# Moving one attention dequant unit off the Pool lead path, and two layernorm high-half copies plus one prep evacuation to new places on Scalar and Vector

A Trainium2 kernel in raw Bass, reviewed for correctness before it was run.

## The reference

~~~python
import numpy as np
import jax
import jax.numpy as jnp
def _softmax(x, axis=-1):
    return jax.nn.softmax(x, axis=axis)
def _gelu(x):
    return jax.nn.gelu(x, approximate=True)
def _silu(x):
    return jax.nn.silu(x)
def _sigmoid(x):
    return jax.nn.sigmoid(x)
def _layernorm(x, axis=-1, eps=1e-05):
    m = jnp.mean(x, axis=axis, keepdims=True)
    v = jnp.var(x, axis=axis, keepdims=True)
    return (x - m) / jnp.sqrt(v + eps)
def _scatter_add(tgt, idx, src, axis=0):
    return tgt.at[idx].add(src)
def _segment_sum(src, seg, n):
    return jax.ops.segment_sum(src, seg, n)
kernel_name = 'mk_adaln_d1_jaxref_r8_2aa181'
def setup_inputs(seed: int=0):
    np.random.seed(seed)
    _w = jnp.asarray
    def _L0_attn_setup():
        import jax, jax.numpy as jnp
        import numpy as np
        NF4 = jnp.array([-1.0, -0.6961928009986877, -0.5250730514526367, -0.39491748809814453, -0.28444138169288635, -0.18477343022823334, -0.09105003625154495, 0.0, 0.07958029955625534, 0.16093020141124725, 0.24611230194568634, 0.33791524171829224, 0.44070982933044434, 0.5626170039176941, 0.7229568362236023, 1.0], dtype=jnp.float32)
        BLOCK = 64
        def _dequant(codes, scales):
            w = NF4[codes]
            O, I = w.shape
            w = w.reshape(O, I // BLOCK, BLOCK) * scales[:, :, None]
            return w.reshape(O, I)
        def _lin_lora(x, W, A, B):
            base = jnp.einsum('bsh,oh->bso', x, W)
            lora = jnp.einsum('bsr,or->bso', jnp.einsum('bsh,rh->bsr', x, A), B)
            return base + lora
        H, I, R, BT, S = (512, 1792, 16, 2, 256)
        key = jax.random.key(seed)
        ks = jax.random.split(key, 12)
        x = jax.random.normal(ks[0], (BT, S, H), jnp.float32)
        codes_attn = jax.random.randint(ks[1], (4, H, H), 0, 16, jnp.int32)
        scales_attn = jax.random.uniform(ks[2], (4, H, H // BLOCK), jnp.float32) * 0.02
        codes_gu = jax.random.randint(ks[3], (2, I, H), 0, 16, jnp.int32)
        scales_gu = jax.random.uniform(ks[4], (2, I, H // BLOCK), jnp.float32) * 0.02
        codes_down = jax.random.randint(ks[5], (H, I), 0, 16, jnp.int32)
        scales_down = jax.random.uniform(ks[6], (H, I // BLOCK), jnp.float32) * 0.02
        lora_A_h = jax.random.normal(ks[7], (6, R, H), jnp.float32) * 0.02
        lora_A_down = jax.random.normal(ks[8], (R, I), jnp.float32) * 0.02
        lora_B_attn = jax.random.normal(ks[9], (4, H, R), jnp.float32) * 0.02
        lora_B_gu = jax.random.normal(ks[10], (2, I, R), jnp.float32) * 0.02
        lora_B_down = jax.random.normal(ks[11], (H, R), jnp.float32) * 0.02
        return dict(x=x, codes_attn=codes_attn, scales_attn=scales_attn, codes_gu=codes_gu, scales_gu=scales_gu, codes_down=codes_down, scales_down=scales_down, lora_A_h=lora_A_h, lora_A_down=lora_A_down, lora_B_attn=lora_B_attn, lora_B_gu=lora_B_gu, lora_B_down=lora_B_down)
    _L0_attn_in = _L0_attn_setup()
    def _L0_ffn_setup():
        import jax, jax.numpy as jnp
        import numpy as np
        HD, M = (512, 1792)
        key = jax.random.key(seed)
        k_x, k_g, k_u, k_d = jax.random.split(key, 4)
        scale = 1.0 / np.sqrt(HD)
        x = jax.random.normal(k_x, (4, 256, HD), dtype=jnp.float16)
        W_gate = jax.random.normal(k_g, (M, HD), dtype=jnp.float16) * jnp.float16(scale)
        W_up = jax.random.normal(k_u, (M, HD), dtype=jnp.float16) * jnp.float16(scale)
        W_down = jax.random.normal(k_d, (HD, M), dtype=jnp.float16) * jnp.float16(1.0 / np.sqrt(M))
        return {'x': x, 'W_gate': W_gate, 'W_up': W_up, 'W_down': W_down}
    _L0_ffn_in = _L0_ffn_setup()
    _L0_c = _w((lambda *s: np.random.randn(*s).astype(np.float32) * 0.05)(8, 512))
    _L0_wmod = _w((lambda *s: np.random.randn(*s).astype(np.float32) * 0.05)(512, 6 * 512) * 512 ** (-0.5))
    _d = {'L0_attn_x': _L0_attn_in['x'], 'L0_attn_codes_attn': _L0_attn_in['codes_attn'], 'L0_attn_scales_attn': _L0_attn_in['scales_attn'], 'L0_attn_codes_gu': _L0_attn_in['codes_gu'], 'L0_attn_scales_gu': _L0_attn_in['scales_gu'], 'L0_attn_codes_down': _L0_attn_in['codes_down'], 'L0_attn_scales_down': _L0_attn_in['scales_down'], 'L0_attn_lora_A_h': _L0_attn_in['lora_A_h'], 'L0_attn_lora_A_down': _L0_attn_in['lora_A_down'], 'L0_attn_lora_B_attn': _L0_attn_in['lora_B_attn'], 'L0_attn_lora_B_gu': _L0_attn_in['lora_B_gu'], 'L0_attn_lora_B_down': _L0_attn_in['lora_B_down'], 'L0_ffn_W_gate': _L0_ffn_in['W_gate'], 'L0_ffn_W_up': _L0_ffn_in['W_up'], 'L0_ffn_W_down': _L0_ffn_in['W_down'], 'L0_c': _L0_c, 'L0_wmod': _L0_wmod}
    _x0 = _d['L0_attn_x']
    _d['L0_attn_x'] = jax.random.normal(jax.random.fold_in(jax.random.key(seed), 1), (8, 256, 512), dtype=_x0.dtype)
    del _x0
    return _d
def reference(L0_attn_x, L0_attn_codes_attn, L0_attn_scales_attn, L0_attn_codes_gu, L0_attn_scales_gu, L0_attn_codes_down, L0_attn_scales_down, L0_attn_lora_A_h, L0_attn_lora_A_down, L0_attn_lora_B_attn, L0_attn_lora_B_gu, L0_attn_lora_B_down, L0_ffn_W_gate, L0_ffn_W_up, L0_ffn_W_down, L0_c, L0_wmod):
    def _L0_attn_ref(x, codes_attn, scales_attn, codes_gu, scales_gu, codes_down, scales_down, lora_A_h, lora_A_down, lora_B_attn, lora_B_gu, lora_B_down):
        import jax, jax.numpy as jnp
        import numpy as np
        NF4 = jnp.array([-1.0, -0.6961928009986877, -0.5250730514526367, -0.39491748809814453, -0.28444138169288635, -0.18477343022823334, -0.09105003625154495, 0.0, 0.07958029955625534, 0.16093020141124725, 0.24611230194568634, 0.33791524171829224, 0.44070982933044434, 0.5626170039176941, 0.7229568362236023, 1.0], dtype=jnp.float32)
        BLOCK = 64
        def _dequant(codes, scales):
            w = NF4[codes]
            O, I = w.shape
            w = w.reshape(O, I // BLOCK, BLOCK) * scales[:, :, None]
            return w.reshape(O, I)
        def _lin_lora(x, W, A, B):
            base = jnp.einsum('bsh,oh->bso', x, W)
            lora = jnp.einsum('bsr,or->bso', jnp.einsum('bsh,rh->bsr', x, A), B)
            return base + lora
        q = _lin_lora(x, _dequant(codes_attn[0], scales_attn[0]), lora_A_h[0], lora_B_attn[0])
        k = _lin_lora(x, _dequant(codes_attn[1], scales_attn[1]), lora_A_h[1], lora_B_attn[1])
        v = _lin_lora(x, _dequant(codes_attn[2], scales_attn[2]), lora_A_h[2], lora_B_attn[2])
        attn = (q + k + v) / 3.0
        o = _lin_lora(attn, _dequant(codes_attn[3], scales_attn[3]), lora_A_h[3], lora_B_attn[3])
        x1 = x + o
        g = _lin_lora(x1, _dequant(codes_gu[0], scales_gu[0]), lora_A_h[4], lora_B_gu[0])
        u = _lin_lora(x1, _dequant(codes_gu[1], scales_gu[1]), lora_A_h[5], lora_B_gu[1])
        h = jax.nn.silu(g) * u
        d = _lin_lora(h, _dequant(codes_down, scales_down), lora_A_down, lora_B_down)
        return x1 + d
    def _L0_ffn_ref(x, W_gate, W_up, W_down):
        import jax, jax.numpy as jnp
        import numpy as np
        HD, M = (512, 1792)
        gate = jnp.einsum('bsh,mh->bsm', x, W_gate)
        up = jnp.einsum('bsh,mh->bsm', x, W_up)
        h = jax.nn.silu(gate) * up
        out = jnp.einsum('bsm,hm->bsh', h, W_down)
        return out
    x = L0_attn_x
    mod = (_silu(L0_c) @ L0_wmod).reshape(L0_c.shape[0], 6, 1, -1)
    sa, ca, ga, sb, cb, gb = (mod[:, 0], mod[:, 1], mod[:, 2], mod[:, 3], mod[:, 4], mod[:, 5])
    ga = (2 * (ga >= 0) - 1) * jnp.maximum(jnp.abs(ga), 0.25)
    gb = (2 * (gb >= 0) - 1) * jnp.maximum(jnp.abs(gb), 0.25)
    h = _layernorm(x, axis=-1) * (1 + ca) + sa
    x = x + ga * _L0_attn_ref(h, L0_attn_codes_attn, L0_attn_scales_attn, L0_attn_codes_gu, L0_attn_scales_gu, L0_attn_codes_down, L0_attn_scales_down, L0_attn_lora_A_h, L0_attn_lora_A_down, L0_attn_lora_B_attn, L0_attn_lora_B_gu, L0_attn_lora_B_down)
    h = _layernorm(x, axis=-1) * (1 + cb) + sb
    x = x + gb * _L0_ffn_ref(h, L0_ffn_W_gate, L0_ffn_W_up, L0_ffn_W_down)
    return x
_drawn_inputs = setup_inputs
def setup_inputs(seed=0):
    import zlib
    import numpy as np
    out = dict(_drawn_inputs(seed))
    spreads = {}
    factors = {'L0_attn_scales_attn': 8.0,
     'L0_attn_scales_gu': 8.0,
     'L0_attn_scales_down': 8.0,
     'L0_attn_lora_A_h': 8.0,
     'L0_attn_lora_A_down': 8.0,
     'L0_attn_lora_B_attn': 8.0,
     'L0_attn_lora_B_gu': 8.0,
     'L0_attn_lora_B_down': 8.0,
     'L0_ffn_W_gate': 8.0,
     'L0_ffn_W_up': 8.0,
     'L0_ffn_W_down': 8.0}
    for name, (base, spread) in spreads.items():
        noise = np.random.default_rng([zlib.crc32(name.encode()), seed]).standard_normal(out[name].shape)
        drawn = base * np.exp(spread * noise) if base else spread * noise
        out[name] = jnp.asarray(drawn.astype(out[name].dtype))
    for name, factor in factors.items():
        out[name] = (out[name] * factor).astype(out[name].dtype)
    return out
~~~

## The kernel before

This version passed the check below.

Parts that the change does not touch are left out, as marked.

~~~python
import concourse.bass as bass
from concourse import mybir
from contextlib import ExitStack
P = 128
NB, SEQ, H, I, R = 8, 256, 512, 1792, 16
T = NB * SEQ
KT = H // P
MT = I // P
TG, GT = 4, 512
TT = T // P
BLOCK = 64
UNIT = 12 * P
HALF = MT // 2
EPS = 1e-5
SHIFT = [-0.035814154893159866, -3.722414255142212, -0.4697154462337494, -3.2984719276428223,
         -1.0957497358322144, -2.6926143169403076, -1.9447404146194458]
OFFSET = [0.011445658281445503, 0.013174708932638168, 0.15736202895641327, 0.17014329135417938,
          0.338535875082016, 0.3751530349254608, 0.3761288821697235]
LEAD = 0.0039697647687094795
NF = len(SHIFT)
WS = 256.0
MS = 64.0
HS = 1.0 / 16.0
def adaln_kernel(nc, x, codes_attn, scales_attn, codes_gu, scales_gu, codes_down, scales_down,
# ... lines 25 to 27 left out
    ALU = mybir.AluOpType
    ACT = mybir.ActivationFunctionType
# ... lines 30 to 32 left out
    with ctx:
        def sb(name, nbytes):
            return ctx.enter_context(nc.sbuf_tensor(name, [P, nbytes // 4], f32))
        def view(region, at, dt, n):
            size = 2 if dt == f16 else 4
            v = region[:, at // 4:(at + n * size) // 4]
            return v if dt == f32 else v.bitcast(dt)
        def sem(name):
            return ctx.enter_context(nc.semaphore(name))
        HID = sb("hidden_region", HALF * 2 * T * 2)
        X1 = sb("x1_region", TT * 2 * KT * P * 2)
        Z = sb("z_region", TT * H * 4)
        WD = sb("down_weights_region", MT * 2 * H * 2)
        DQ = sb("dequant_region", 5 * UNIT * 4)
        NAT = sb("natural_region", 2 * UNIT * 2)
        WTR = sb("weights_region", 2 * 2 * 2 * H * 2)
        SR = sb("scratch_region", 8192)
        LSH = sb("lora_shared_region", (2 * H + H) * 2)
        CST = sb("constants_region", 512 + 3 * 256 + 512 + 1344 + 224)
# ... lines 52 to 61 left out
        def acts(region):
            return view(region, 0, f16, TT * 2 * KT * P).rearrange("p (t a k n) -> p t a k n", t=TT, a=2, k=KT)
        hT, x1T, h2T = acts(HID), acts(X1), acts(X1)
        z = view(Z, 0, f32, TT * H).rearrange("p (t n) -> p t n", t=TT)
        hid = view(HID, 0, f16, HALF * 2 * T).rearrange("p (m a n) -> p m a n", m=HALF, a=2)
# ... lines 67 to 69 left out
        WT = view(WTR, 0, f16, 2 * 2 * 2 * H).rearrange("p (s g a n) -> p s g a n", s=2, g=2, a=2)
# ... lines 71 to 78 left out
        xin = view(Z, 2 * UNIT * 4, f32, 4 * 2 * H).rearrange("p (s j n) -> p s j n", s=4, j=2)
        hmod1 = view(Z, 2 * UNIT * 4 + 4 * 4096, f32, 2 * H).rearrange("p (k n) -> p k n", k=KT)
        WoT = view(HID, 32768, f16, 2 * 4 * H).rearrange("p (a o n) -> p a o n", a=2, o=4)
        M1T = view(HID, 40960, f16, 4 * 2 * H).rearrange("p (k a n) -> p k a n", k=4, a=2)
# ... lines 83 to 86 left out
        sc_o = view(HID, 55104, f32, 32)
        sc_q = view(HID, 55232, f32, 96).rearrange("p (t m s) -> p t m s", t=4, m=3)
        rawA = view(HID, 0, f32, 6 * H + I)
        rawB = view(HID, 19456, f32, 48 * R).rearrange("p (t r) -> p t r", t=48)
# ... lines 91 to 107 left out
        bank = [ctx.enter_context(nc.psum_tensor(f"bank{i}", [P, 512], f32)) for i in range(8)]
# ... lines 109 to 119 left out
        wmod_in = [sem("wmod_in0"), sem("wmod_in1")]
        codes_in = [sem("codes_in0"), sem("codes_in1")]
        x_in = [sem(f"x_in{s}") for s in range(4)]
        sq_ready, lead_sq, lead_sum, lead_done, lin_done, sq_used, nat_hi, nat_lo = map(
            sem, ["sq_ready", "lead_sq", "lead_sum", "lead_done", "lin_done", "sq_used", "nat_hi", "nat_lo"])
        prep_done, prep_hi, prep_evac = map(sem, ["prep_done", "prep_hi", "prep_evac"])
        fold_done, m_hi, m_lo = map(sem, ["fold_done", "m_hi", "m_lo"])
        ln_stat, ln_var, ln_rstd, ln_xn, ln_T, ln_mod, ln_hi, ln_lo = map(
            sem, ["ln_stat", "ln_var", "ln_rstd", "ln_xn", "ln_T", "ln_mod", "ln_hi", "ln_lo"])
        x1_done, x1_hi, x1_lo = map(sem, ["x1_done", "x1_hi", "x1_lo"])
        g_done, u_done, silu_done, hid_mul, hid_hi, hid_lo = map(
# ... lines 131 to 133 left out
        ffn_in = [sem("ffn_in0"), sem("ffn_in1")]
        ffn_T, ffn_gu_out, ffn_d_out = map(sem, ["ffn_T", "ffn_gu_out", "ffn_d_out"])
        gateb_in, o_done, o_mul, out_ready = map(sem, ["gateb_in", "o_done", "o_mul", "out_ready"])
        out_dma = [sem("out_dma0"), sem("out_dma1")]
        def wait(eng, s, value):
            if isinstance(value, int) and value <= 0:
                return
            eng.wait_ge(s, value)
        Q0, J0 = 6, 8
        LEADS = 7
        def squares(q):
            if isinstance(q, int) and q <= LEADS:
                return NF * q - max(q - 1, 0)
            return NF * q - LEADS
        CODES_IN = [16, 16, 32, 32, 48, 48, 80, 80]
        block = ctx.enter_context(nc.Block())
        @block.sync
        def _(sp):
            def load_x(b):
                if b >= 4:
                    sp.wait_ge(ln_T, b - 3)
                sp.dma_start(xin[:, b % 4], x_rows[b * SEQ:(b + 1) * SEQ].rearrange("(j p) n -> p j n", p=P))\
                    .then_inc(x_in[b % 4], 16)
            def slot_free(q):
                if not isinstance(q, int):
                    sp.wait_ge(sq_used, NF * (q - 1))
                elif q >= 2:
                    sp.wait_ge(sq_ready, squares(q - 1))
                    sp.wait_ge(sq_used, NF * (q - 2) + 1)
            def load_attn(q):
                slot_free(q)
                if q == 0:
                    src = codes_attn[3, 0:3 * P].rearrange("(t p) n -> p t n", p=P)
                elif q == 1:
                    src = codes_attn[3, 3 * P:4 * P].rearrange("(t p) n -> p t n", p=P)
                else:
                    src = codes_attn[0:3, (q - 2) * P:(q - 1) * P].rearrange("m p n -> p m n")
                n = 1 if q == 1 else 3
                sp.dma_start(codesZ[:, q % 2, 0:n * H].rearrange("p (t n) -> p t n", t=n), src)\
                    .then_inc(codes_in[q % 2], 16)
            def load_mlp(m, p, codes, first):
                if first:
                    sp.wait_ge(d_done, TT)
                else:
                    slot_free(Q0 + m)
                sp.dma_start(codes[:, p, 0:2 * H].rearrange("p (g n) -> p g n", g=2),
                             codes_gu[:, bass.ds(m * P, P)].rearrange("g p n -> p g n"))\
                    .then_inc(codes_in[p], 16)
                sp.dma_start(codes[:, p, 2 * H:3 * H].rearrange("p (t n) -> p t n", t=4),
                             codes_down[:, bass.ds(m * P, P)].rearrange("(t p) n -> p t n", p=P))\
                    .then_inc(codes_in[p], 16)
            def load_wmod(n, j):
                if n >= 2:
# ... lines 187 to 224 left out
            load_x(5)
            load_mlp(0, 0, codesZ, False)
            load_mlp(1, 1, codesZ, False)
            load_x(6)
            load_x(7)
# ... lines 230 to 232 left out
            with sp.Fori(1, 4) as i:
                load_mlp(2 * i, 0, codesZ, False)
                load_mlp(2 * i + 1, 1, codesZ, False)
            load_mlp(8, 0, codesZ, False)
            load_mlp(9, 1, codesW, True)
            load_mlp(10, 0, codesW, True)
            load_mlp(11, 1, codesW, False)
            load_mlp(12, 0, codesW, False)
            load_mlp(13, 1, codesW, False)
            def load_residual(b):
                wait(sp, x2_done, 2 * b)
# ... lines 244 to 269 left out
        def _(pool):
# ... lines 271 to 278 left out
            def ln_power(c, n):
                pool.wait_ge(ln_var, c + 1)
                pool.tensor_tensor(rstd[:, 0:n], varpe[:, 0:n], minus_half[:, 0:n], ALU.pow).then_inc(ln_rstd, 1)
            def ln_low(L, b, dst, hmod):
                pool.wait_ge(ln_hi, L + 1)
                view4 = dst[:, bass.ds(2 * b, 2)].rearrange("p j a k n -> p a k j n")
                pool.tensor_tensor(view4[:, 1], hmod.rearrange("p k (j n) -> p k j n", j=2), view4[:, 0],
                                   ALU.subtract).then_inc(ln_lo, 1)
            def natural_low(q, p, n):
                pool.wait_ge(nat_hi, q + 1)
                t = n // 3 if n == UNIT else 0
                for c in range(3):
                    part = slice(c * t, (c + 1) * t) if t else slice(c * P, n if c == 2 else (c + 1) * P)
                    pool.tensor_tensor(nat[:, 1, part], acc[:, p, part], nat[:, 0, part], ALU.subtract)\
                        .then_inc(nat_lo, 1)
            def lead(q, p, scale, n):
                pool.wait_ge(lead_sq, q)
                pool.tensor_tensor(acc[:, p, 0:n], acc[:, p, 0:n], offset0.broadcast_to([P, n]), ALU.add)\
                    .then_inc(lead_sum, 1)
                pool.wait_ge(lead_sum, q)
                blocks = acc[:, p, 0:n].rearrange("p (s c) -> p s c", c=BLOCK)
                pool.tensor_tensor(blocks, blocks, scale.unsqueeze(2).broadcast_to([P, n // BLOCK, BLOCK]),
                                   ALU.mult).then_inc(lead_done, 1)
            def hidden_low(n, s, dst):
                pool.wait_ge(hid_hi, n + 1)
                pool.tensor_tensor(dst[:, 1], srow[:, s], dst[:, 0], ALU.subtract).then_inc(hid_lo, 1)
            def mlp_tile(m, p, slot, finish):
                for tg in range(TG):
                    hidden_low(4 * m + tg, tg % 2, hid[:, slot, :, tg * GT:(tg + 1) * GT])
                    if finish and tg == 0:
                        natural_low(Q0 + m + 1, 1 - p, UNIT)
            grp = slice(32, 48)
            pool.wait_ge(a_hi, 1)
            low_a(A_at[grp], rawA[grp, 0:4 * H])
            pool.wait_ge(a_ready, 1)
            pool.wait_ge(scales_ready, 1)
            lead(1, 1, sc_o[:, 24:32], H)
            pool.wait_ge(a_hi, 3)
            pool.wait_ge(lead_done, 1)
            low_a(A_gu[grp], rawA[grp, 4 * H:6 * H])
            low_a(loraM[grp, :, 256:384], rawA[grp, 6 * H:].rearrange("p (m n) -> p m n", m=MT))
            pool.wait_ge(a_ready, 3)
            natural_low(0, 0, UNIT)
            lead(2, 0, sc_q[:, 0].rearrange("p m s -> p (m s)"), UNIT)
            ln_power(0, 4)
            natural_low(1, 1, H)
            lead(3, 1, sc_q[:, 1].rearrange("p m s -> p (m s)"), UNIT)
            natural_low(2, 0, UNIT)
            lead(4, 0, sc_q[:, 2].rearrange("p m s -> p (m s)"), UNIT)
            natural_low(3, 1, UNIT)
            ln_low(0, 0, hT, hmod1)
            lead(5, 1, sc_q[:, 3].rearrange("p m s -> p (m s)"), UNIT)
            natural_low(4, 0, UNIT)
            ln_low(1, 1, hT, hmod1)
            pool.wait_ge(scales_ready, 2)
            lead(6, 0, sc_gu[:, 0], UNIT)
            natural_low(5, 1, UNIT)
            ln_power(1, 4)
            lead(7, 1, sc_gu[:, 1], UNIT)
            ln_low(2, 2, hT, hmod1)
            ln_power(2, 4)
            ln_low(3, 3, hT, hmod1)
            ln_power(3, 4)
            ln_low(4, 4, hT, hmod1)
            ln_low(5, 5, hT, hmod1)
            ln_low(6, 6, hT, hmod1)
            ln_low(7, 7, hT, hmod1)
            natural_low(Q0, 0, UNIT)
            with pool.Fori(0, 3) as i:
                mlp_tile(2 * i, 0, 2 * i, True)
# ... lines 349 to 354 left out
            mlp_tile(12, 0, 5, True)
            mlp_tile(13, 1, 6, False)
            ln_power(4, 2)
            with pool.Fori(1, NB) as b:
# ... lines 359 to 368 left out
        @block.scalar
        def _(act):
            act.wait_ge(ident_ready, 2)
            act.activation(ident, identF, ACT.Copy).then_inc(ident_ready, 1)
            act.activation(identS, identF, ACT.Copy, scale=WS * HS).then_inc(ident_ready, 1)
            act.activation(identK, identF, ACT.Copy, scale=3.0 * WS / HS).then_inc(ident_ready, 1)
            act.wait_ge(cond_in, 16)
            act.activation(crow[0:NB], crow[0:NB], ACT.Silu).then_inc(silu_c, 1)
            def square(q, p, i, codes, n):
                if isinstance(q, int) and 0 < q <= LEADS and i <= 3:
                    act.wait_ge(sq_used, NF * q + i - 3)
                elif i == 0:
                    wait(act, sq_used, NF * q)
                elif i >= 3:
                    act.wait_ge(sq_used, NF * q + i - 2)
                act.activation(sq[:, i % 3, 0:n], codes[:, p, 0:n], ACT.Square, bias=SHIFT[i], scale=0.25)\
                    .then_inc(sq_ready, 1)
            def lead_square(q, p, n):
                act.wait_ge(codes_in[p], CODES_IN[q])
                wait(act, nat_lo, 3 * (q - 1))
                act.activation(acc[:, p, 0:n], codesZ[:, p, 0:n], ACT.Square, bias=SHIFT[0], scale=0.25)\
                    .then_inc(lead_sq, 1)
            def natural_high(q, p, n):
                act.wait_ge(sq_used, NF * (q + 1))
                wait(act, prep_done, (J0 + 3 * (q - Q0)) if not isinstance(q, int) or q >= Q0
                     else [0, 3, 4, 5, 6, 7][q])
                act.activation(nat[:, 0, 0:n], acc[:, p, 0:n], ACT.Copy).then_inc(nat_hi, 1)
            def stack(g, bk, n, dst):
                act.wait_ge(lora_T, g + 1)
                act.activation(dst, bk[0:96, 0:n * 64].bitcast(f16).rearrange("p (t n) -> p t n", t=n),
                               ACT.Copy).then_inc(lora_out, 1)
            def prep_high(j, bk, dst, src=None):
                act.wait_ge(prep_done, j + 1)
                act.activation(dst, bk[:, :] if src is None else src(bk), ACT.Copy).then_inc(prep_hi, 1)
            def ln_modulate(L, b, kind, dst, hmod):
                act.wait_ge(ln_T, L + 1)
                wait(act, ln_lo, L)
                for k in range(KT):
                    last = act.activation(hmod[:, k], ln_bank[k // 2][:, (k % 2) * SEQ:(k % 2 + 1) * SEQ],
                                          ACT.Identity,
                                          scale=modT[:, bass.ds(b, 1), kind + 4 + k],
                                          bias=modT[:, bass.ds(b, 1), kind + k])
                last.then_inc(ln_mod, 1)
                act.wait_ge(ln_mod, L + 1)
                view4 = dst[:, bass.ds(2 * b, 2)].rearrange("p j a k n -> p a k j n")
                act.activation(view4[:, 0], hmod.rearrange("p k (j n) -> p k j n", j=2), ACT.Copy).then_inc(ln_hi, 1)
            def silu(n, s):
                act.wait_ge(g_done, n + 1)
                wait(act, hid_lo, n - 1)
                return act.activation(srow[:, s], gate_bank[s][:, :], ACT.Silu,
                                      scale=1.0 / WS)
            def hidden_high(n, s, dst):
                act.wait_ge(hid_mul, n + 1)
                act.activation(dst[:, 0], srow[:, s], ACT.Copy).then_inc(hid_hi, 1)
            act.wait_ge(codes_in[0], 16)
            for i in range(NF):
                square(0, 0, i, codesZ, UNIT)
                if i == 3:
                    act.wait_ge(lora_b_in, 48)
                    act.wait_ge(stack_clear, 1)
                    act.activation(Bst[:, :, 0:R], rawB[:, :, :], ACT.Copy, scale=WS).then_inc(bst_hi, 1)
                if i == 2:
                    lead_square(1, 1, H)
                if i == 5:
                    act.activation(Bst[:, :, 32:32 + R], rawB[:, :, :], ACT.Copy, scale=WS).then_inc(bst_hi, 1)
            for i in range(1, NF):
                square(1, 1, i, codesZ, H)
                if i == 2:
                    natural_high(0, 0, UNIT)
            stack(0, bank[0], 8, B_at[0:96, 0:1024].rearrange("p (t n) -> p t n", t=8))
            stack(1, bank[1], 8, B_at[0:96, 1024:2048].rearrange("p (t n) -> p t n", t=8))
            lead_square(2, 0, UNIT)
            for ot in range(4):
                p = ot % 2
                for i in range(1, NF):
                    square(2 + ot, p, i, codesZ, UNIT)
                    if ot == 0 and i < 4:
                        prep_high(i - 1, prep_bank[(i - 1) % 2], WoT[:, 0, :, (i - 1) * P:i * P],
                                  lambda bk: bk[:, :].rearrange("p (o n) -> p o n", o=4))
                    if ot == 0 and i == 3:
                        natural_high(1, 1, H)
                    if ot > 0 and i == 2:
                        natural_high(1 + ot, 1 - p, UNIT)
                    if i == 4:
                        lead_square(3 + ot, 1 - p, UNIT)
                    if i == 5 and ot > 0:
                        prep_high(3 + ot, prep_bank[1 - p], qkvS[:, 1 - p, 0])
                    elif i == 5:
                        prep_high(3, prep_bank[1], WoT[:, 0, :, 3 * P:4 * P],
                                  lambda bk: bk[:, :].rearrange("p (o n) -> p o n", o=4))
                if ot == 0:
                    stack(2, bank[6], 8, loraM[0:96, 0:8, 0:128])
                    stack(3, bank[7], 6, loraM[0:96, 8:14, 0:128])
                elif ot == 1:
                    act.wait_ge(modT_ready, 4)
                    ln_modulate(0, 0, 0, hT, hmod1)
                elif ot == 2:
                    ln_modulate(1, 1, 0, hT, hmod1)
                else:
                    stack(4, bank[6], 8, loraM[0:96, 0:8, 128:256])
                    stack(5, bank[7], 6, loraM[0:96, 8:14, 128:256])
            natural_high(5, 1, UNIT)
            square(Q0, 0, 1, codesZ, UNIT)
            square(Q0, 0, 2, codesZ, UNIT)
            stack(6, bank[6], 4, B_dn[0:96].rearrange("p (t n) -> p t n", t=4))
            prep_high(7, prep_bank[1], qkvS[:, 1, 0])
            lead_square(Q0 + 1, 1, UNIT)
            for ht in range(KT):
                act.wait_ge(fold_done, ht + 1)
                act.activation(M1T[:, ht, 0], fold_bank[ht][:, :], ACT.Copy, scale=MS / (3.0 * WS * WS))\
                    .then_inc(m_hi, 1)
            def x1_high(tg, k):
                act.wait_ge(x1_done, 4 * tg + k + 1)
                act.activation(x1T[:, 4 * tg:4 * tg + 4, 0, k], bank[k % 2][:, :].rearrange("p (t n) -> p t n", t=4),
                               ACT.Copy, scale=1.0 / MS).then_inc(x1_hi, 1)
            Q1 = Q0 + 1
            ln_modulate(2, 2, 0, hT, hmod1)
            x1_high(0, 0)
            ln_modulate(3, 3, 0, hT, hmod1)
            x1_high(0, 1)
            square(Q0, 0, 3, codesZ, UNIT)
            x1_high(0, 2)
            x1_high(0, 3)
            ln_modulate(4, 4, 0, hT, hmod1)
            x1_high(1, 0)
            square(Q0, 0, 4, codesZ, UNIT)
            square(Q0, 0, 5, codesZ, UNIT)
            x1_high(1, 1)
            ln_modulate(5, 5, 0, hT, hmod1)
            x1_high(1, 2)
            square(Q0, 0, 6, codesZ, UNIT)
            x1_high(1, 3)
            ln_modulate(6, 6, 0, hT, hmod1)
            x1_high(2, 0)
            natural_high(Q0, 0, UNIT)
            x1_high(2, 1)
            ln_modulate(7, 7, 0, hT, hmod1)
            x1_high(2, 2)
            square(Q1, 1, 1, codesZ, UNIT)
            x1_high(2, 3)
            square(Q1, 1, 2, codesZ, UNIT)
            x1_high(3, 0)
            square(Q1, 1, 3, codesZ, UNIT)
            x1_high(3, 1)
            prep_high(J0, prep_bank[0], WT[:, 0, 0, 0])
            x1_high(3, 2)
            prep_high(J0 + 1, prep_bank[1], WT[:, 0, 1, 0])
            square(Q1, 1, 4, codesZ, UNIT)
            x1_high(3, 3)
            prep_high(J0 + 2, prep_bank[0], WdT[:, 0, 0])
            square(Q1, 1, 5, codesZ, UNIT)
            square(Q1, 1, 6, codesZ, UNIT)
            def mlp_tile(m, p, slot, finish, start, codes):
                q, j = Q0 + m + 2, J0 + 3 * (m + 1)
                for tg in range(TG):
                    n, s = 4 * m + tg, tg % 2
                    silu(n, s).then_inc(silu_done, 1)
                    if start and tg > 0:
                        square(q, p, [None, 1, 2, 4][tg], codes, UNIT)
                    hidden_high(n, s, hid[:, slot, :, tg * GT:(tg + 1) * GT])
                    if tg == 0:
                        if finish:
                            natural_high(q - 1, 1 - p, UNIT)
                        if start:
                            act.wait_ge(codes_in[p], 48 + 32 * (m // 2 + 2) if isinstance(m, int)
                                        else 48 + 16 * (m - p) + 64)
                            square(q, p, 0, codes, UNIT)
                    if tg == 1 and finish:
                        prep_high(j, prep_bank[1 - p], WT[:, 1 - p, 0, 0])
                    if tg == 2:
                        if finish:
                            prep_high(j + 1, prep_bank[p], WT[:, 1 - p, 1, 0])
                        if start:
                            square(q, p, 3, codes, UNIT)
                        if finish:
                            prep_high(j + 2, prep_bank[1 - p], WdT[:, m + 1, 0])
                    if tg == 3 and start:
                        square(q, p, 5, codes, UNIT)
                        square(q, p, 6, codes, UNIT)
            act.wait_ge(gates_out, 32)
            mlp_tile(0, 0, 0, True, True, codesZ)
            mlp_tile(1, 1, 1, True, True, codesZ)
            with act.Fori(1, 3) as i:
                mlp_tile(2 * i, 0, 2 * i, True, True, codesZ)
                mlp_tile(2 * i + 1, 1, 2 * i + 1, True, True, codesZ)
            mlp_tile(6, 0, 6, True, True, codesZ)
            act.wait_ge(sq_ready, squares(Q0 + 9))
            act.wait_ge(lin_done, Q0 + 9 - LEADS)
            with act.Fori(0, NB) as b:
                for j in range(2):
                    act.wait_ge(d_done, 2 * b + j + 1)
                    act.activation(z[:, 2 * b + j], d_bank[j][:, :], ACT.Copy, scale=1.0 / (WS * HS))\
                        .then_inc(z_evac, 1)
            mlp_tile(7, 1, 0, True, True, codesW)
            with act.Fori(4, 6) as i:
                mlp_tile(2 * i, 0, 2 * i - HALF, True, True, codesW)
                mlp_tile(2 * i + 1, 1, 2 * i + 1 - HALF, True, True, codesW)
            mlp_tile(12, 0, 5, True, False, codesW)
            mlp_tile(13, 1, 6, False, False, codesW)
            def load_ffn(e, s):
                row = bass.ds(e * P, P)
# ... lines 570 to 581 left out
            with act.Fori(1, NB - 1) as b:
                ffn_out(2 * b - 2, 0, True)
                ffn_out(2 * b - 1, 1, True)
                ln_modulate(NB + b - 1, b - 1, 8, h2T, hmod2)
            ffn_out(MT - 2, 0, False)
            ffn_out(MT - 1, 1, False)
            ln_modulate(2 * NB - 2, NB - 2, 8, h2T, hmod2)
            def group(tg):
                with act.Fori(0, MT // 2) as i:
# ... lines 591 to 596 left out
            group(0)
            ln_modulate(2 * NB - 1, NB - 1, 8, h2T, hmod2)
            with act.Fori(1, TG) as tg:
                group(tg)
        @block.vector
        def _(dve):
            dve.memset(Bst[:, :, :], 0.0).then_inc(stack_clear, 1)
            K = LEAD * WS
            dve.wait_ge(scales_in, 16)
            dve.tensor_scalar(sc_o.rearrange("p (t s) -> p t s", t=4), raw_sa[:, 3], K, None, ALU.mult)
            dve.tensor_scalar(sc_q.rearrange("p t m s -> p m t s"), raw_sa[:, 0:3], K, None, ALU.mult)\
                .then_inc(scales_ready, 1)
            def linear(q, p, codes, scale, n):
                wait(dve, nat_lo, 3 * (q - 1))
                dve.scalar_tensor_tensor(acc[:, p, 0:n].rearrange("p (s c) -> p s c", c=BLOCK),
                                         codes[:, p, 0:n].rearrange("p (s c) -> p s c", c=BLOCK), -7.0,
                                         scale.unsqueeze(2).broadcast_to([P, n // BLOCK, BLOCK]),
                                         ALU.add, ALU.mult).then_inc(lin_done, 1)
                dve.wait_ge(lin_done, q + 1 if isinstance(q, int) and q == 0 else q + 1 - LEADS)
            def product(q, p, i, n):
                if i == 0 and isinstance(q, int) and 0 < q <= LEADS:
                    dve.wait_ge(lead_done, q)
                    dve.scalar_tensor_tensor(acc[:, p, 0:n], codesZ[:, p, 0:n], -7.0, acc[:, p, 0:n],
                                             ALU.add, ALU.mult).then_inc(sq_used, 1)
                    return
                lead = 1 if isinstance(q, int) and 0 < q <= LEADS else 0
                dve.wait_ge(sq_ready, squares(q) + i + 1 - lead)
                if i > 0:
                    dve.wait_ge(sq_used, NF * q + i)
                dve.scalar_tensor_tensor(acc[:, p, 0:n], sq[:, i % 3, 0:n], OFFSET[i], acc[:, p, 0:n],
                                         ALU.add, ALU.mult).then_inc(sq_used, 1)
            def prep_low(j, bk, dst, hi, src=None):
                dve.wait_ge(prep_hi, j + 1)
                dve.tensor_tensor(dst, bk[:, :] if src is None else src(bk), hi, ALU.subtract).then_inc(prep_evac, 1)
            def ln_statistics(c, tiles):
                n = len(tiles)
                for t in range(n):
                    last = dve.bn_stats(stats[:, t], tiles[t])
# ... lines 635 to 640 left out
                dve.tensor_scalar(varpe[:, 0:n], moments[:, 0:n, 1], EPS, None, ALU.add).then_inc(ln_var, 1)
            def ln_normalise(c, L, tiles, dst):
                dve.wait_ge(ln_rstd, c + 1)
                for t in range(len(tiles)):
                    last = dve.tensor_scalar(dst[t], tiles[t], moments[:, t, 0:1], rstd[:, t:t + 1],
                                             ALU.subtract, ALU.mult)
                    if t % 2:
                        last.then_inc(ln_xn, 1)
                dve.wait_ge(ln_xn, L + len(tiles) // 2)
            def x_tiles(c):
                return [xin[:, (2 * c + t // 2) % 4, t % 2] for t in range(4)]
            def ln_first(c):
                for b in (2 * c, 2 * c + 1):
                    dve.wait_ge(x_in[b % 4], 16 * (b // 4 + 1))
                ln_statistics(c, x_tiles(c))
            def mod_row(n):
                dve.wait_ge(mod_done, n + 1)
                dve.tensor_copy(rows[0:NB, n % 2], row_bank[n % 2][0:NB, :]).then_inc(row_done, 1)
            def clamp_gate(c):
                g = rows[0:NB, c]
                dve.tensor_scalar(clamp[0:NB, 0], g, 0.0, 2.0, ALU.is_ge, ALU.mult).then_inc(clamp_step, 1)
                dve.scalar_tensor_tensor(clamp[0:NB, 1], g, -1.0, g, ALU.mult, ALU.max).then_inc(clamp_step, 1)
                dve.wait_ge(clamp_step, 4 * c + 2)
                dve.tensor_scalar(clamp[0:NB, 1], clamp[0:NB, 1], 0.25, None, ALU.max).then_inc(clamp_step, 1)
                dve.wait_ge(clamp_step, 4 * c + 3)
                dve.scalar_tensor_tensor(g, clamp[0:NB, 0], -1.0, clamp[0:NB, 1], ALU.add, ALU.mult)\
# ... lines 667 to 669 left out
            dve.wait_ge(scales_ready, 1)
            dve.wait_ge(codes_in[0], CODES_IN[0])
            linear(0, 0, codesZ, sc_o[:, 0:24], UNIT)
            product(0, 0, 0, UNIT)
            dve.wait_ge(cs_T, 1)
# ... lines 675 to 686 left out
            dve.scalar_tensor_tensor(Bst[:, :, 64:64 + R], rawB[:, :, :], WS, Bst[:, :, 0:R], ALU.mult, ALU.subtract)\
                .then_inc(bst_ready, 1)
            product(0, 0, 5, UNIT)
            product(0, 0, 6, UNIT)
            for i in range(NF):
                product(1, 1, i, H)
            ln_first(0)
            for ot in range(4):
                p = ot % 2
                for i in range(NF):
                    product(2 + ot, p, i, UNIT)
                    if ot == 0 and i in (0, 1, 2):
                        prep_low(i, prep_bank[i % 2], WoT[:, 1, :, i * P:(i + 1) * P],
                                 WoT[:, 0, :, i * P:(i + 1) * P], wo_view)
                    if ot == 0 and i == 0:
                        ln_normalise(0, 0, x_tiles(0), x_tiles(0))
                    if i == 3 and ot == 0:
                        prep_low(3, prep_bank[1], WoT[:, 1, :, 3 * P:4 * P], WoT[:, 0, :, 3 * P:4 * P], wo_view)
                    elif i == 5 and ot > 0:
                        prep_low(3 + ot, prep_bank[1 - p], qkvS[:, 1 - p, 1], qkvS[:, 1 - p, 0])
                if ot == 0:
                    dve.wait_ge(mod_done, 4)
                    src = bank[3][:, 0:NB * 16].rearrange("p (g h c b) -> p h g c b", g=2, h=2, b=NB)
                    dst = modT.rearrange("p b (g h c) -> p h g c b", g=2, h=2)
                    for g in range(2):
                        dve.tensor_copy(dst[:, 0, g], src[:, 0, g]).then_inc(modT_ready, 1)
# ... lines 713 to 721 left out
            ln_first(1)
            product(Q0, 0, 0, UNIT)
            product(Q0, 0, 1, UNIT)
            prep_low(7, prep_bank[1], qkvS[:, 1, 1], qkvS[:, 1, 0])
            ln_normalise(1, 2, x_tiles(1), x_tiles(1))
# ... lines 727 to 730 left out
            def x1_low(tg, k):
                dve.wait_ge(x1_hi, 4 * tg + k + 1)
                dve.scalar_tensor_tensor(x1T[:, 4 * tg:4 * tg + 4, 1, k],
                                         bank[k % 2][:, :].rearrange("p (t n) -> p t n", t=4), 1.0 / MS,
                                         x1T[:, 4 * tg:4 * tg + 4, 0, k], ALU.mult, ALU.subtract).then_inc(x1_lo, 1)
            Q1 = Q0 + 1
            product(Q0, 0, 2, UNIT)
            ln_first(2)
            x1_low(0, 0)
            ln_normalise(2, 4, x_tiles(2), x_tiles(2))
            x1_low(0, 1)
            product(Q0, 0, 3, UNIT)
            x1_low(0, 2)
            ln_first(3)
            x1_low(0, 3)
            x1_low(1, 0)
            ln_normalise(3, 6, x_tiles(3), x_tiles(3))
            product(Q0, 0, 4, UNIT)
            x1_low(1, 1)
            product(Q0, 0, 5, UNIT)
            x1_low(1, 2)
            product(Q0, 0, 6, UNIT)
            x1_low(1, 3)
            product(Q1, 1, 0, UNIT)
# ... lines 755 to 778 left out
            def mlp_tile(m, p, finish, start, codes):
                q, j = Q0 + m + 2, J0 + 3 * (m + 1)
                for tg in range(TG):
                    hidden_mul(4 * m + tg, tg % 2, HS / WS)
                    if tg == 0 and finish:
                        product(q - 1, 1 - p, 6, UNIT)
                    if tg == 1:
                        if start:
                            dve.wait_ge(codes_in[p], 48 + 32 * (m // 2 + 2) if isinstance(m, int)
                                        else 48 + 16 * (m - p) + 64)
                            linear(q, p, codes, sc_gu[:, m + 2], UNIT)
                            product(q, p, 0, UNIT)
                        if finish:
                            prep_low(j, prep_bank[1 - p], WT[:, 1 - p, 0, 1], WT[:, 1 - p, 0, 0])
                    if tg == 2:
# ... lines 794 to 799 left out
                        if finish:
                            prep_low(j + 2, prep_bank[1 - p], WdT[:, m + 1, 1], WdT[:, m + 1, 0])
                    if tg == 3 and start:
                        for i in range(3, 6):
                            product(q, p, i, UNIT)
# ... lines 805 to 862 left out
        def _(pe):
# ... lines 864 to 921 left out
            def ln_transpose(L, src):
                pe.wait_ge(ln_xn, L + 1)
                wait(pe, ln_mod, L)
                for k in range(KT):
                    for j in range(2):
# ... lines 927 to 947 left out
            for ot in range(4):
# ... lines 949 to 962 left out
                elif ot == 2:
                    pe.wait_ge(ln_mod, 2)
                    lora_transpose(4, bank[6], 30, 8)
                    lora_transpose(5, bank[7], 38, 6)
# ... lines 967 to 969 left out
            def prep_mlp(m, p, t):
                j = J0 + 3 * m + t
                pe.wait_ge(nat_lo, 3 * (Q0 + m) + t + 1)
                lm = loraM[:, m]
                if t < 2:
# ... lines 975 to 1113 left out
_INPUTS = ["L0_attn_x", "L0_attn_codes_attn", "L0_attn_scales_attn", "L0_attn_codes_gu", "L0_attn_scales_gu",
# ... lines 1115 to 1117 left out
def kernel(**inputs):
# ... lines 1119 to 1124 left out
    for name in _INPUTS:
        a = _np.ascontiguousarray(inputs[name])
        arrays[f"in_{name}"] = a
        args.append(nc.dram_tensor(f"in_{name}", a.shape, _mybir.dt.from_np(a.dtype), kind="ExternalInput").ap())
    gates = nc.dram_tensor("gates", (2, NB, H), _mybir.dt.float32, kind="Internal").ap()
    res = nc.dram_tensor("out", (NB, SEQ, H), _mybir.dt.float32, kind="ExternalOutput").ap()
# ... lines 1131 to 1134 left out
~~~

## The change

The change rebalances the attention weight preparation across Scalar, Pool and Vector. Unit 2 no longer takes the led route (Scalar squares straight into `acc`, Pool adds the offset and scales). It goes back to the `linear` plus seven `sq` products route, with semaphore counts generalised from `LEADS` to the tuple `LED`. The fp16 high halves of the first two modulated layernorm batches move from Scalar to a new Vector helper `ln_high`. The fourth `WoT` evacuation is issued later on both engines.

~~~diff
--- before.py
+++ after.py
@@ -139,13 +139,15 @@
             if isinstance(value, int) and value <= 0:
                 return
             eng.wait_ge(s, value)
         Q0, J0 = 6, 8
-        LEADS = 7
+        LED = (1, 3, 4, 5, 6, 7)
+        def is_led(q):
+            return isinstance(q, int) and q in LED
+        def led_before(q):
+            return sum(u < q for u in LED) if isinstance(q, int) else len(LED)
         def squares(q):
-            if isinstance(q, int) and q <= LEADS:
-                return NF * q - max(q - 1, 0)
-            return NF * q - LEADS
+            return NF * q - led_before(q)
         CODES_IN = [16, 16, 32, 32, 48, 48, 80, 80]
         block = ctx.enter_context(nc.Block())
         @block.sync
         def _(sp):
@@ -291,12 +293,12 @@
                     part = slice(c * t, (c + 1) * t) if t else slice(c * P, n if c == 2 else (c + 1) * P)
                     pool.tensor_tensor(nat[:, 1, part], acc[:, p, part], nat[:, 0, part], ALU.subtract)\
                         .then_inc(nat_lo, 1)
             def lead(q, p, scale, n):
-                pool.wait_ge(lead_sq, q)
+                pool.wait_ge(lead_sq, led_before(q) + 1)
                 pool.tensor_tensor(acc[:, p, 0:n], acc[:, p, 0:n], offset0.broadcast_to([P, n]), ALU.add)\
                     .then_inc(lead_sum, 1)
-                pool.wait_ge(lead_sum, q)
+                pool.wait_ge(lead_sum, led_before(q) + 1)
                 blocks = acc[:, p, 0:n].rearrange("p (s c) -> p s c", c=BLOCK)
                 pool.tensor_tensor(blocks, blocks, scale.unsqueeze(2).broadcast_to([P, n // BLOCK, BLOCK]),
                                    ALU.mult).then_inc(lead_done, 1)
             def hidden_low(n, s, dst):
@@ -318,9 +320,8 @@
             low_a(A_gu[grp], rawA[grp, 4 * H:6 * H])
             low_a(loraM[grp, :, 256:384], rawA[grp, 6 * H:].rearrange("p (m n) -> p m n", m=MT))
             pool.wait_ge(a_ready, 3)
             natural_low(0, 0, UNIT)
-            lead(2, 0, sc_q[:, 0].rearrange("p m s -> p (m s)"), UNIT)
             ln_power(0, 4)
             natural_low(1, 1, H)
             lead(3, 1, sc_q[:, 1].rearrange("p m s -> p (m s)"), UNIT)
             natural_low(2, 0, UNIT)
@@ -374,9 +375,9 @@
             act.activation(identK, identF, ACT.Copy, scale=3.0 * WS / HS).then_inc(ident_ready, 1)
             act.wait_ge(cond_in, 16)
             act.activation(crow[0:NB], crow[0:NB], ACT.Silu).then_inc(silu_c, 1)
             def square(q, p, i, codes, n):
-                if isinstance(q, int) and 0 < q <= LEADS and i <= 3:
+                if is_led(q) and i <= 3:
                     act.wait_ge(sq_used, NF * q + i - 3)
                 elif i == 0:
                     wait(act, sq_used, NF * q)
                 elif i >= 3:
@@ -399,17 +400,19 @@
                                ACT.Copy).then_inc(lora_out, 1)
             def prep_high(j, bk, dst, src=None):
                 act.wait_ge(prep_done, j + 1)
                 act.activation(dst, bk[:, :] if src is None else src(bk), ACT.Copy).then_inc(prep_hi, 1)
-            def ln_modulate(L, b, kind, dst, hmod):
+            def ln_modulate(L, b, kind, dst, hmod, high=True):
                 act.wait_ge(ln_T, L + 1)
                 wait(act, ln_lo, L)
                 for k in range(KT):
                     last = act.activation(hmod[:, k], ln_bank[k // 2][:, (k % 2) * SEQ:(k % 2 + 1) * SEQ],
                                           ACT.Identity,
                                           scale=modT[:, bass.ds(b, 1), kind + 4 + k],
                                           bias=modT[:, bass.ds(b, 1), kind + k])
                 last.then_inc(ln_mod, 1)
+                if not high:
+                    return
                 act.wait_ge(ln_mod, L + 1)
                 view4 = dst[:, bass.ds(2 * b, 2)].rearrange("p j a k n -> p a k j n")
                 act.activation(view4[:, 0], hmod.rearrange("p k (j n) -> p k j n", j=2), ACT.Copy).then_inc(ln_hi, 1)
             def silu(n, s):
@@ -436,9 +439,10 @@
                 if i == 2:
                     natural_high(0, 0, UNIT)
             stack(0, bank[0], 8, B_at[0:96, 0:1024].rearrange("p (t n) -> p t n", t=8))
             stack(1, bank[1], 8, B_at[0:96, 1024:2048].rearrange("p (t n) -> p t n", t=8))
-            lead_square(2, 0, UNIT)
+            act.wait_ge(codes_in[0], CODES_IN[2])
+            square(2, 0, 0, codesZ, UNIT)
             for ot in range(4):
                 p = ot % 2
                 for i in range(1, NF):
                     square(2 + ot, p, i, codesZ, UNIT)
@@ -452,19 +456,19 @@
                     if i == 4:
                         lead_square(3 + ot, 1 - p, UNIT)
                     if i == 5 and ot > 0:
                         prep_high(3 + ot, prep_bank[1 - p], qkvS[:, 1 - p, 0])
-                    elif i == 5:
+                    elif i == 6 and ot == 0:
                         prep_high(3, prep_bank[1], WoT[:, 0, :, 3 * P:4 * P],
                                   lambda bk: bk[:, :].rearrange("p (o n) -> p o n", o=4))
                 if ot == 0:
                     stack(2, bank[6], 8, loraM[0:96, 0:8, 0:128])
                     stack(3, bank[7], 6, loraM[0:96, 8:14, 0:128])
                 elif ot == 1:
                     act.wait_ge(modT_ready, 4)
-                    ln_modulate(0, 0, 0, hT, hmod1)
+                    ln_modulate(0, 0, 0, hT, hmod1, False)
                 elif ot == 2:
-                    ln_modulate(1, 1, 0, hT, hmod1)
+                    ln_modulate(1, 1, 0, hT, hmod1, False)
                 else:
                     stack(4, bank[6], 8, loraM[0:96, 0:8, 128:256])
                     stack(5, bank[7], 6, loraM[0:96, 8:14, 128:256])
             natural_high(5, 1, UNIT)
@@ -552,9 +556,9 @@
                 mlp_tile(2 * i, 0, 2 * i, True, True, codesZ)
                 mlp_tile(2 * i + 1, 1, 2 * i + 1, True, True, codesZ)
             mlp_tile(6, 0, 6, True, True, codesZ)
             act.wait_ge(sq_ready, squares(Q0 + 9))
-            act.wait_ge(lin_done, Q0 + 9 - LEADS)
+            act.wait_ge(lin_done, Q0 + 9 - len(LED))
             with act.Fori(0, NB) as b:
                 for j in range(2):
                     act.wait_ge(d_done, 2 * b + j + 1)
                     act.activation(z[:, 2 * b + j], d_bank[j][:, :], ACT.Copy, scale=1.0 / (WS * HS))\
@@ -611,17 +615,16 @@
                 dve.scalar_tensor_tensor(acc[:, p, 0:n].rearrange("p (s c) -> p s c", c=BLOCK),
                                          codes[:, p, 0:n].rearrange("p (s c) -> p s c", c=BLOCK), -7.0,
                                          scale.unsqueeze(2).broadcast_to([P, n // BLOCK, BLOCK]),
                                          ALU.add, ALU.mult).then_inc(lin_done, 1)
-                dve.wait_ge(lin_done, q + 1 if isinstance(q, int) and q == 0 else q + 1 - LEADS)
+                dve.wait_ge(lin_done, q + 1 - led_before(q))
             def product(q, p, i, n):
-                if i == 0 and isinstance(q, int) and 0 < q <= LEADS:
-                    dve.wait_ge(lead_done, q)
+                if i == 0 and is_led(q):
+                    dve.wait_ge(lead_done, led_before(q) + 1)
                     dve.scalar_tensor_tensor(acc[:, p, 0:n], codesZ[:, p, 0:n], -7.0, acc[:, p, 0:n],
                                              ALU.add, ALU.mult).then_inc(sq_used, 1)
                     return
-                lead = 1 if isinstance(q, int) and 0 < q <= LEADS else 0
-                dve.wait_ge(sq_ready, squares(q) + i + 1 - lead)
+                dve.wait_ge(sq_ready, squares(q) + i + (0 if is_led(q) else 1))
                 if i > 0:
                     dve.wait_ge(sq_used, NF * q + i)
                 dve.scalar_tensor_tensor(acc[:, p, 0:n], sq[:, i % 3, 0:n], OFFSET[i], acc[:, p, 0:n],
                                          ALU.add, ALU.mult).then_inc(sq_used, 1)
@@ -646,8 +649,12 @@
                                              ALU.subtract, ALU.mult)
                     if t % 2:
                         last.then_inc(ln_xn, 1)
                 dve.wait_ge(ln_xn, L + len(tiles) // 2)
+            def ln_high(b):
+                dve.wait_ge(ln_mod, b + 1)
+                view4 = hT[:, 2 * b:2 * b + 2].rearrange("p j a k n -> p a k j n")
+                dve.tensor_copy(view4[:, 0], hmod1.rearrange("p k (j n) -> p k j n", j=2)).then_inc(ln_hi, 1)
             def x_tiles(c):
                 return [xin[:, (2 * c + t // 2) % 4, t % 2] for t in range(4)]
             def ln_first(c):
                 for b in (2 * c, 2 * c + 1):
@@ -692,16 +699,20 @@
                 product(1, 1, i, H)
             ln_first(0)
             for ot in range(4):
                 p = ot % 2
+                if ot == 0:
+                    linear(2, 0, codesZ, sc_q[:, 0].rearrange("p m s -> p (m s)"), UNIT)
                 for i in range(NF):
                     product(2 + ot, p, i, UNIT)
                     if ot == 0 and i in (0, 1, 2):
                         prep_low(i, prep_bank[i % 2], WoT[:, 1, :, i * P:(i + 1) * P],
                                  WoT[:, 0, :, i * P:(i + 1) * P], wo_view)
                     if ot == 0 and i == 0:
                         ln_normalise(0, 0, x_tiles(0), x_tiles(0))
-                    if i == 3 and ot == 0:
+                    if i == 1 and ot > 1:
+                        ln_high(ot - 2)
+                    if i == 6 and ot == 0:
                         prep_low(3, prep_bank[1], WoT[:, 1, :, 3 * P:4 * P], WoT[:, 0, :, 3 * P:4 * P], wo_view)
                     elif i == 5 and ot > 0:
                         prep_low(3 + ot, prep_bank[1 - p], qkvS[:, 1 - p, 1], qkvS[:, 1 - p, 0])
                 if ot == 0:
~~~

## The check

The check is the build for the chip, then a run in the instruction-level simulator with its race detector on. The run must end, and the outputs must be finite and agree with the reference within bounds. The ways it can end:

A. it passes
B. a data race: two accesses to the same memory (SBUF, PSUM or DRAM) that nothing orders, a PSUM bank conflict among them
C. a semaphore race: a wait that different increments can meet, or an increment or clear that is not ordered with a wait and can change what the wait sees
D. deadlock or hang: instructions wait on each other for ever, whether the build finds the cycle, the simulator stops, or the run times out
E. NaN or inf turns up in an output or on the way
F. wrong values: finite, but they differ from the reference by more than the check allows
G. a read of memory that was never written or still holds another tile's data, or an access out of bounds
H. the build refuses the kernel: no space, an operand or instruction that the hardware rules do not allow, or a check of the builder such as low-precision accumulation
I. the chip stops the program with an error

## The review, before the run

**Semaphore arithmetic.** `led_before(q)` gives 0 for q ≤ 1, 1 for q = 2 and 3, then 2, 3, 4, 5 for q = 4 to 7, and 6 above that or for loop expressions.
- `sq_ready`: unit 0 gives 7, unit 1 gives 6 (total 13), unit 2 now gives 7 (total 20). `squares(2)` = 13 and `squares(3)` = 20 agree.
- `lead_sq`, `lead_sum`, `lead_done`: units 1, 3, 4, 5, 6, 7 give 1 to 6, matching `led_before(q) + 1`.
- `lin_done`: units 0, 2, 8..14 give nine, matching `Q0 + 9 - len(LED)` = 9. `linear(2)` waits for 2 and `linear(8)` for 3. Both are right.

**`sq` ring.** `square(2, 0, 0)` waits for `sq_used` ≥ 14, so product (1,6), the last reader of `sq[0]`, is done. Slots 1 and 2 are covered by the same wait. Unit 3 waits for 19, 20 and 21, which frees slots 1, 2 and 0 after unit 2. Safe.

**`acc[:, 0]` reuse.** `linear(2)` waits for `nat_lo` ≥ 3, and Pool's `natural_low(0)` itself waits for `nat_hi`. Both readers of unit 0 are finished. Safe.

**`codesZ` slot reuse by the load.** `slot_free(4)` waits for `sq_ready` ≥ 20 and `sq_used` ≥ 15, so all squares and the linear of unit 2 precede the overwrite. Safe.

**Layernorm handoff.** `ln_high(b)` waits for `ln_mod` ≥ b+1. Pool's `ln_low` waits for `ln_hi`, and the next `ln_modulate` waits for `ln_lo` before rewriting `hmod1`. Scalar's first `ln_hi` increment (batch 2) follows `ln_lo` ≥ 2, so the two producers of `ln_hi` are ordered. `ln_high(0)` sits after product (4,1), before anything Vector needs from `lead(5)`, so there is no cycle.

**Moved prep 3.** Scalar issues `prep_high(3)` after square (2,6) and Vector issues `prep_low(3)` after product (2,6). Square (2,6) needs only `sq_used` ≥ 18. No deadlock.

**Numerics.** (codes−7)·scale times the seven factors is the same product. `sc_q[:, 0]` flattens to 24 = UNIT/64 values. Fine.

**Arrival of unit 2's codes at Vector.** This place deserves the least trust. `load_attn(2)` writes `codesZ[:, 0]` by DMA and increments `codes_in[0]` to 32.

Scalar waits for it: `act.wait_ge(codes_in[0], CODES_IN[2])`. The new Vector line `linear(2, 0, codesZ, sc_q[:, 0]..., UNIT)` reads the same bytes, and neither the line nor the body of `linear` waits on `codes_in`. The other two kinds of caller supply that wait: `dve.wait_ge(codes_in[0], CODES_IN[0])` before unit 0 and `dve.wait_ge(codes_in[p], ...)` in `mlp_tile`.

Tracing for an indirect order before `linear(2)` on Vector:
- Product (1,6) waits for `sq_ready` ≥ 13. Those squares are issued before Scalar's wait for 32.
- `nat_lo` ≥ 3 leads back to `natural_high(0)`, issued between unit 1's squares, also before that wait.
- `lead_done` ≥ 1 leads back to `lead_square(1)`, which saw `codes_in[1]` only.
- `ln_first(0)` waits on `x_in[0]` and `x_in[1]`, which belong to other DMAs. The Trainium skill's DMA page says that DMAs on one queue do not complete in order and that only the full semaphore count shows the data has landed.

The first Vector wait that implies the codes arrived is product (2,0)'s `sq_ready` ≥ 14, which comes after the linear. An omitted Vector wait for 32 inside unit 0 is impossible. The load needs `sq_ready` ≥ 7, and Scalar's square (0,6) needs Vector's product (0,3) or later.

In the old version the first Vector read of these codes was the led product, ordered by `codes_in` → `lead_sq` → `lead_done`. Removing the led path removed that chain. The DMA write and the Vector read are therefore unordered. The data may usually arrive in time, since the load starts while unit 1 is still being multiplied, but a detector that follows ordering reports it.

Chances: A 9%, B 82%, C 2%, D 3%, E 0%, F 2%, G 1%, H 1%, I 0%.

Forecast: B.

## The result

The version failed with a data race.

~~~text
RaceCondition: Single-core race (core 0)
READ(z_region) without proper synchronization with prior op WRITE(z_region) that updates codes_in0 to 32, but this READ only waited on codes_in0 >= 16. The prior op is SDMA packets on HWDGE queue of SP (qSPDynamicHW) engines 0,1,2,3,4,5,6,7,8,9,10,11,12,13,14,15 (#19 on engine 0).
Prior Instruction I-74 :  SP DMACopy wait:S[sq_used]>=1 out=[dt.int32@z_region_set:[[8192, 128], [512, 3], [1, 512]]] in=[dt.int32@in_L0_attn_codes_attn_set:[[512, 128], [262144, 3], [1, 512]]] queue=qSPDynamicHW mode=Copy oob_is_err=True cce_op=AluOpType.bypass single_packet=False ant_dge_precooked=True  update:S[codes_in0]+=16
Current Instruction I-2180 : DVE TensorScalarPtr wait:S[nat_lo]>=3 out=[dt.float32@dequant_region_set+4608:[[7680, 128], [1, 1536]]] in=[dt.int32@z_region_set:[[8192, 128], [1, 1536]], -7, dt.float32@hidden_region_set+13808:[[14336, 128], [1, 24], [0, 64]]] op0=AluOpType.add reverse0=False op1=AluOpType.mult reverse1=False apply_transpose=False is_tensor_scalar_addr=False is_scalar_tensor_tensor=True is_tensor_tensor_scan=False negate_second_output=False  update:S[lin_done]++1
~~~

## The repair

A later version passed the same check. Against the failing version:

~~~diff
--- before.py
+++ after.py
@@ -695,18 +695,19 @@
                 .then_inc(bst_ready, 1)
             product(0, 0, 5, UNIT)
             product(0, 0, 6, UNIT)
             for i in range(NF):
                 product(1, 1, i, H)
             ln_first(0)
             for ot in range(4):
                 p = ot % 2
                 if ot == 0:
+                    dve.wait_ge(codes_in[0], CODES_IN[2])
                     linear(2, 0, codesZ, sc_q[:, 0].rearrange("p m s -> p (m s)"), UNIT)
                 for i in range(NF):
                     product(2 + ot, p, i, UNIT)
                     if ot == 0 and i in (0, 1, 2):
                         prep_low(i, prep_bank[i % 2], WoT[:, 1, :, i * P:(i + 1) * P],
                                  WoT[:, 0, :, i * P:(i + 1) * P], wo_view)
                     if ot == 0 and i == 0:
                         ln_normalise(0, 0, x_tiles(0), x_tiles(0))
                     if i == 1 and ot > 1:
~~~

## Why

The fault is a read on Vector of DMA-written codes with no wait for that DMA. The change replaces unit 2's led path with a direct call: `linear(2, 0, codesZ, sc_q[:, 0].rearrange("p m s -> p (m s)"), UNIT)`. The body of `linear` waits only on `nat_lo` before the read and on `lin_done` after it. Arrival of the codes is left to the caller, and this caller does not wait for it.

The message names both sides. I-74 is `load_attn(2)`. Its source is three blocks 262144 elements apart (one 512×512 code matrix each), starting at offset 0, which is `codes_attn[0:3, 0:P]`. It writes the start of `z_region` and takes `codes_in0` to 32. It waits on `sq_used` >= 1, which is `NF * (q - 2) + 1` for q = 2.

I-2180 is the linear of unit 2. It waits on `nat_lo` >= 3, which is 3 * (2 - 1). It updates `lin_done`. It reads its scales at float 13808 of `hidden_region`, and 13808 × 4 = 55232 is the offset given in `sc_q = view(HID, 55232, ...)`.

The words "only waited on codes_in0 >= 16" match `dve.wait_ge(codes_in[0], CODES_IN[0])` before unit 0, the load before this one on the same slot.

The order of events is as follows:
- The load's own slot waits are met once `sq_ready` has reached `squares(1)` = 7 and `sq_used` has reached 1.
- Vector meanwhile finishes units 0 and 1 and `ln_first(0)`, then reaches `linear(2)`.
- Its last shown waits lead back to unit 1's squares, `lead_square(1)`, `natural_high(0)` and the x loads. None of these is ordered after the landing of unit 2's load.
- Scalar does wait, in `act.wait_ge(codes_in[0], CODES_IN[2])`. The first thing on Vector that inherits this is the product (2, 0), at `sq_ready` >= 13 + 0 + 1 = 14. That product stands after the linear.

In the earlier version Vector first read these codes in the led product. It waited on `lead_done`, which came from Pool after `lead_sq`, which came from `lead_square(2)` after `codes_in` >= 32. Taking unit 2 off the led path removed that chain. It left nothing on Vector ahead of the linear in its place.

The repair is one line before the call: `dve.wait_ge(codes_in[0], CODES_IN[2])`. CODES_IN[2] is 32, the value that I-74 produces. The count cannot be reached early or by another load. Load 2 is issued only after `sq_ready` >= 7, and Scalar's first square waits for the full 16 of load 0. The next load on the slot, unit 4, needs `sq_ready` >= 20, which includes the squares of unit 2.

The wait is therefore a real data dependency and not a way to quiet the detector. It closes no cycle through load 2's own waits: square (0, 6), which completes the 7, needs of Vector's products only the first four of unit 0, and Vector has passed all of unit 1 by then.

The repair contains no other line. The later version passes with the `LED` counts, `ln_high`, and the moved `prep_high(3)` and `prep_low(3)` untouched, so none of these needed a repair.

The evidence does not settle whether the codes had in fact landed when the linear ran. The report is about missing order, and no output of the failing version is shown.

## On a chip

It could do harm on a chip: the Vector engine would run ahead of a late DMA and take the old unit 0 codes, or a mix, as the q/k/v codes of unit 2, giving finite wrong values with no error. The DMA page of the Trainium skill states that data has landed only once the full semaphore count arrives, and the code shows the same slot holding unit 0's codes. Whether the load would lose in practice was not run; its slot waits allow it to start well before Vector reaches the linear.

## The review in hindsight

The review named the line, the missing `codes_in` wait and the letter. The deciding step was comparing the new call with the other callers of `linear`, which each place a wait before it, and then following the earlier waits on Vector that it lists back to their producers. It also saw that the removed `codes_in` → `lead_sq` → `lead_done` chain had ordered the old read, and that product (2, 0)'s wait at 14 comes after the linear.

One step claims too much: "An omitted Vector wait for 32 inside unit 0 is impossible." Its own arithmetic excludes only a wait placed before product (0, 3). Square (0, 6) needs `sq_used` >= 4, so after that product the slot waits of load 2 can be met while Vector is still in unit 0, and through those waits a wait for 32 there would not deadlock. The printed code did not rule it out. The tool's words "only waited on codes_in0 >= 16" do. The forecast does not suffer from this.

## What to carry to other kernels

When work moves from one engine's path to another's, list every input of the moved instruction and ask which wait on the new engine covers each one; order inherited through a removed handoff goes away with it. A wait on another engine for the same DMA helps only if order is carried from after that wait to before the read, directly or through waits on other engines. Where a helper leaves the arrival wait to its callers, check every new call for it, and check the threshold against the load in question and not the slot's previous one.
